# Reordering of the attention phase's per-unit schedule across the tensor, vector and GpSimd engines

A Trainium2 kernel in raw Bass, reviewed for correctness before it was run.

## The reference

~~~python
import numpy as np
import jax
import jax.numpy as jnp
def _softmax(x, axis=-1):
    return jax.nn.softmax(x, axis=axis)
def _gelu(x):
    return jax.nn.gelu(x, approximate=True)
def _silu(x):
    return jax.nn.silu(x)
def _sigmoid(x):
    return jax.nn.sigmoid(x)
def _layernorm(x, axis=-1, eps=1e-05):
    m = jnp.mean(x, axis=axis, keepdims=True)
    v = jnp.var(x, axis=axis, keepdims=True)
    return (x - m) / jnp.sqrt(v + eps)
def _scatter_add(tgt, idx, src, axis=0):
    return tgt.at[idx].add(src)
def _segment_sum(src, seg, n):
    return jax.ops.segment_sum(src, seg, n)
kernel_name = 'mk_prb_d1_jaxref_r8_8176f8'
def setup_inputs(seed: int=0):
    np.random.seed(seed)
    _w = jnp.asarray
    def _L0_attn_setup():
        import jax, jax.numpy as jnp
        import numpy as np
        B, S, D, H, DH = (4, 256, 128, 16, 64)
        SCALE = 1.0 / DH ** 0.5
        LN_EPS = 1e-05
        def _layer_norm(x, gamma, beta):
            mu = jnp.mean(x, axis=-1, keepdims=True)
            var = jnp.mean(jnp.square(x - mu), axis=-1, keepdims=True)
            return gamma * (x - mu) * jax.lax.rsqrt(var + LN_EPS) + beta
        key = jax.random.key(seed)
        ks = jax.random.split(key, 5)
        h = jax.random.normal(ks[0], (B, S, D), dtype=jnp.float32)
        Wq = SCALE * jax.random.normal(ks[1], (D, H * DH), dtype=jnp.float32)
        Wk = SCALE * jax.random.normal(ks[2], (D, H * DH), dtype=jnp.float32)
        Wv = SCALE * jax.random.normal(ks[3], (D, H * DH), dtype=jnp.float32)
        Wo = SCALE * jax.random.normal(ks[4], (H * DH, D), dtype=jnp.float32)
        gamma = jnp.ones((D,), dtype=jnp.float32)
        beta = jnp.zeros((D,), dtype=jnp.float32)
        return {'h': h, 'Wq': Wq, 'Wk': Wk, 'Wv': Wv, 'Wo': Wo, 'gamma': gamma, 'beta': beta}
    _L0_attn_in = _L0_attn_setup()
    def _L0_ffn_setup():
        import jax, jax.numpy as jnp
        import numpy as np
        D_MODEL, D_FF, N_EXPERTS, TOP_K = (128, 256, 8, 2)
        B, S = (2, 256)
        key = jax.random.key(seed)
        ks = jax.random.split(key, 6)
        sd = 1.0 / np.sqrt(D_MODEL)
        sf = 1.0 / np.sqrt(D_FF)
        return {'x': jax.random.normal(ks[0], (B, S, D_MODEL), jnp.float32), 'router_w': jax.random.normal(ks[1], (N_EXPERTS, D_MODEL), jnp.float32) * sd, 'gate_w': jax.random.normal(ks[2], (N_EXPERTS, D_MODEL, D_FF), jnp.float32) * sd, 'gate_b': jnp.zeros((N_EXPERTS, D_FF), jnp.float32), 'up_w': jax.random.normal(ks[3], (N_EXPERTS, D_MODEL, D_FF), jnp.float32) * sd, 'up_b': jnp.zeros((N_EXPERTS, D_FF), jnp.float32), 'down_w': jax.random.normal(ks[4], (N_EXPERTS, D_FF, D_MODEL), jnp.float32) * sf, 'down_b': jnp.zeros((N_EXPERTS, D_MODEL), jnp.float32)}
    _L0_ffn_in = _L0_ffn_setup()
    _d = {'L0_attn_h': _L0_attn_in['h'], 'L0_attn_Wq': _L0_attn_in['Wq'], 'L0_attn_Wk': _L0_attn_in['Wk'], 'L0_attn_Wv': _L0_attn_in['Wv'], 'L0_attn_Wo': _L0_attn_in['Wo'], 'L0_attn_gamma': _L0_attn_in['gamma'], 'L0_attn_beta': _L0_attn_in['beta'], 'L0_ffn_router_w': _L0_ffn_in['router_w'], 'L0_ffn_gate_w': _L0_ffn_in['gate_w'], 'L0_ffn_gate_b': _L0_ffn_in['gate_b'], 'L0_ffn_up_w': _L0_ffn_in['up_w'], 'L0_ffn_up_b': _L0_ffn_in['up_b'], 'L0_ffn_down_w': _L0_ffn_in['down_w'], 'L0_ffn_down_b': _L0_ffn_in['down_b']}
    _x0 = _d['L0_attn_h']
    _d['L0_attn_h'] = jax.random.normal(jax.random.fold_in(jax.random.key(seed), 1), (4, 512, 128), dtype=_x0.dtype)
    del _x0
    return _d
def reference(L0_attn_h, L0_attn_Wq, L0_attn_Wk, L0_attn_Wv, L0_attn_Wo, L0_attn_gamma, L0_attn_beta, L0_ffn_router_w, L0_ffn_gate_w, L0_ffn_gate_b, L0_ffn_up_w, L0_ffn_up_b, L0_ffn_down_w, L0_ffn_down_b):
    def _L0_attn_ref(h, Wq, Wk, Wv, Wo, gamma, beta):
        import jax, jax.numpy as jnp
        import numpy as np
        B, S, D, H, DH = (4, 256, 128, 16, 64)
        SCALE = 1.0 / DH ** 0.5
        LN_EPS = 1e-05
        def _layer_norm(x, gamma, beta):
            mu = jnp.mean(x, axis=-1, keepdims=True)
            var = jnp.mean(jnp.square(x - mu), axis=-1, keepdims=True)
            return gamma * (x - mu) * jax.lax.rsqrt(var + LN_EPS) + beta
        b, s, d = h.shape
        q = (h @ Wq).reshape(b, s, H, DH)
        k = (h @ Wk).reshape(b, s, H, DH)
        v = (h @ Wv).reshape(b, s, H, DH)
        scores = jnp.einsum('bind,bjnd->bijn', q, k) * SCALE
        probs = jax.nn.softmax(scores, axis=2)
        attn_vec = jnp.einsum('bijn,bjnd->bind', probs, v).reshape(b, s, H * DH)
        attn_out = attn_vec @ Wo
        return _layer_norm(h + attn_out, gamma, beta)
    def _L0_ffn_ref(x, router_w, gate_w, gate_b, up_w, up_b, down_w, down_b):
        import jax, jax.numpy as jnp
        import numpy as np
        D_MODEL, D_FF, N_EXPERTS, TOP_K = (128, 256, 8, 2)
        B, S = (2, 256)
        b, s, d = x.shape
        xf = x.reshape(b * s, d)
        n = xf.shape[0]
        router_logits = xf @ router_w.T
        probs = jax.nn.softmax(router_logits, axis=-1)
        topv, topi = jax.lax.top_k(probs, TOP_K)
        mask = jnp.zeros_like(probs).at[jnp.arange(n)[:, None], topi].set(1.0)
        probs = probs * mask
        probs = probs / (probs.sum(axis=-1, keepdims=True) + 1e-09)
        g = jnp.einsum('nd,edf->nef', xf, gate_w) + gate_b
        u = jnp.einsum('nd,edf->nef', xf, up_w) + up_b
        h = jax.nn.silu(g) * u
        expert_out = jnp.einsum('nef,efd->ned', h, down_w) + down_b
        y = jnp.einsum('ne,ned->nd', probs, expert_out)
        return y.reshape(b, s, d)
    x = L0_attn_h
    xn = _layernorm(x, axis=-1)
    x = x + _L0_attn_ref(xn, L0_attn_Wq, L0_attn_Wk, L0_attn_Wv, L0_attn_Wo, L0_attn_gamma, L0_attn_beta) + _L0_ffn_ref(xn, L0_ffn_router_w, L0_ffn_gate_w, L0_ffn_gate_b, L0_ffn_up_w, L0_ffn_up_b, L0_ffn_down_w, L0_ffn_down_b)
    return x
_drawn_inputs = setup_inputs
def setup_inputs(seed=0):
    import zlib
    import numpy as np
    out = dict(_drawn_inputs(seed))
    spreads = {'L0_attn_gamma': (1.0, 0.2),
     'L0_attn_beta': (0.0, 0.1),
     'L0_ffn_gate_b': (0.0, 0.339),
     'L0_ffn_up_b': (0.0, 0.336),
     'L0_ffn_down_b': (0.0, 0.1)}
    factors = {}
    for name, (base, spread) in spreads.items():
        noise = np.random.default_rng([zlib.crc32(name.encode()), seed]).standard_normal(out[name].shape)
        drawn = base * np.exp(spread * noise) if base else spread * noise
        out[name] = jnp.asarray(drawn.astype(out[name].dtype))
    for name, factor in factors.items():
        out[name] = (out[name] * factor).astype(out[name].dtype)
    return out
~~~

## The kernel before

This version passed the check below.

Parts that the change does not touch are left out, as marked.

~~~python
from contextlib import ExitStack
import concourse.bass as bass
from concourse import mybir
ALU = mybir.AluOpType
ACT = mybir.ActivationFunctionType
AX = mybir.AxisListType
F32 = mybir.dt.float32
F32R = mybir.dt.float32r
P = 128
B, S, D = 4, 512, 128
T = B * S
NT = T // P
TB = S // P
DH = 64
NP = 8
E = 8
F = 256
NF = F // P
EPS = 1e-5
SCALE = DH ** -0.5
def layer_kernel(nc: bass.Bass, x, wq, wk, wv, wo, gamma, beta, router_w,
                 gate_w, gate_b, up_w, up_b, down_w, down_b, out):
    xr = x.rearrange("b (t p) d -> p (b t) d", p=P)
    outr = out.rearrange("b (t p) d -> p (b t) d", p=P)
    with ExitStack() as ctx:
        def sb(stack, name, shape, dt=F32):
            return stack.enter_context(nc.sbuf_tensor(name, shape, dt))
        def sem(name):
            return ctx.enter_context(nc.semaphore(name))
# ... lines 30 to 40 left out
        psum = ctx.enter_context(nc.psum_tensor("psum", [P, 8, 512], F32))
# ... lines 42 to 161 left out
                    dve.wait_ge(xt_hi_ready, b + 1)
                    dve.wait_ge(xt_copied, b + 1)
                    dve.tensor_tensor(xt_lo[:, S * b:S * b + S], psum[:, bank_x + b, :],
                                      xt_hi[:, S * b:S * b + S].bitcast(F32), ALU.subtract)\
                       .then_inc(xt_lo_ready, 1)
                dve.wait_ge(rows_turned, 1)
                dve.tensor_copy(biast[:, :, :].rearrange("p a n -> p (a n)"), psum[:, bank_x, 0:2 * E * NF])\
                   .then_inc(rows_kept, 1)
                dve.tensor_copy(rwt[:, :], psum[:, bank_x, 64:64 + E]).then_inc(rows_kept, 1)
                dve.tensor_copy(gb[:, :, :].rearrange("p a n -> p (a n)"), psum[:, bank_x, 128:128 + 2 * D])\
                   .then_inc(rows_kept, 1)
                for t in range(NT):
                    dve.wait_ge(v_ready, 2 * t + 2)
                    dve.tensor_copy(v_all[:, t, 512:1024], psum[:, bank_v + 1 + 2 * (t % 2), :])\
                       .then_inc(v_kept_dve, 1)
                dve.wait_ge(logits_ready, 1)
                dve.tensor_copy(logit[:, :, :].rearrange("p t e -> p (t e)"), psum[:, bank_x, 0:NT * E])\
                   .then_inc(logits_kept, 1)
            @block.tensor
            def _(pe):
                pe.wait_ge(const_made, 3)
                for b in range(B):
                    for k in range(TB):
                        pe.wait_ge(xn_ready, TB * b + k + 1)
                        mm = pe.transpose(psum[:, bank_x + b, P * k:P * k + P], xn[:, TB * b + k, :], ident[:, :])
                    mm.then_inc(xt_turned, 1)
                pe.wait_ge(rows_loaded, 96)
                pe.wait_ge(xt_lo_ready, 1)
                n = 2 * E * NF
                pe.transpose(psum[:, bank_x, 0:n], bias_rows, ident[0:n, 0:n])
                pe.transpose(psum[:, bank_x, 64:64 + E], router_rows, ident[0:E, 0:E])
                for a in range(2):
                    mm = pe.matmul(psum[:, bank_x, 128 + D * a:128 + D * a + D], ones[0:1, :], grow[:, a, :],
                                   start=True, stop=True)
                mm.then_inc(rows_turned, 1)
                pe.wait_ge(wv_split, 2)
                for t in range(NT):
                    pe.wait_ge(xt_lo_ready, t // TB + 1)
                    for half in range(2):
                        if t >= 2:
                            pe.wait_ge((v_kept_act, v_kept_dve)[half], t - 1)
                        bank = psum[:, bank_v + half + 2 * (t % 2), :]
                        cols, tok = slice(512 * half, 512 * half + 512), slice(P * t, P * t + P)
                        pe.matmul(bank, xt_hi[:, tok], wv_hi[:, cols], start=True, stop=False)
                        pe.matmul(bank, xt_hi[:, tok], wv_lo[:, cols], start=False, stop=False)
                        pe.matmul(bank, xt_lo[:, tok], wv_hi[:, cols], start=False, stop=True).then_inc(v_ready, 1)
                pe.wait_ge(rows_kept, 3)
                for t in range(NT):
                    mm = pe.matmul(psum[:, bank_x, E * t:E * t + E], xt[:, P * t:P * t + P], rwt[:, :],
                                   start=True, stop=True)
                mm.then_inc(logits_ready, 1)
        attention_phase(nc, att, sb, sem, psum, ident, ones, xn, xt_hi, xt_lo, wqk, wo_sb, v_all,
                        wqk_hi, wqk_lo, w_split)
def reciprocal_root(dve, small, g, stat_step, step):
    dve.reciprocal(small[:, 2, g], small[:, 1, g]).then_inc(stat_step, 1)
    dve.wait_ge(stat_step, step + 1)
    dve.tensor_tensor(small[:, 3, g], small[:, 2, g], small[:, 2, g], ALU.mult).then_inc(stat_step, 1)
    dve.wait_ge(stat_step, step + 2)
    dve.tensor_tensor(small[:, 3, g], small[:, 3, g], small[:, 0, g], ALU.mult).then_inc(stat_step, 1)
    dve.wait_ge(stat_step, step + 3)
    dve.tensor_scalar(small[:, 3, g], small[:, 3, g], -0.5, 1.5, ALU.mult, ALU.add).then_inc(stat_step, 1)
    dve.wait_ge(stat_step, step + 4)
    dve.tensor_tensor(small[:, 2, g], small[:, 2, g], small[:, 3, g], ALU.mult).then_inc(stat_step, 1)
    dve.wait_ge(stat_step, step + 5)
    return step + 5
def attention_phase(nc, att, sb, sem, psum, ident, ones, xn, xt_hi, xt_lo, wqk, wo_sb, v_all,
                    wqk_hi, wqk_lo, w_split):
    k_stack = sb(att, "k_stack", [P, 2, 2, S], F32R)
    q_stack = sb(att, "q_stack", [P, 2, 2, S], F32R)
    k_ones = sb(att, "k_ones", [DH + 2, 2, 2, S], F32R)
    q_max = sb(att, "q_max", [DH + 2, 2, 2, S], F32R)
    v_pair = sb(att, "v_pair", [P, 2, TB, P])
    probs = sb(att, "probs", [P, 2, TB, 2, S])
    psums = sb(att, "psums", [P, 3, 2, S])
    o_norm = sb(att, "o_norm", [P, S])
    inv_den = sb(att, "inv_den", [P, S])
    guess = sb(att, "guess", [P, S])
    o_raw = sb(att, "o_raw", [P, 2, S])
    share = sb(att, "share", [P, S])
    q_top = sb(att, "q_top", [P, 2, 2 * TB])
    neg = sb(att, "neg", [2 * TB, 2, 2, P], F32R)
    sc_bank, mx_bank = 0, 4
    q_bank, k_bank = mx_bank, mx_bank + 1
    o_psum = psum[:, 6, :]
    den_psum = psum[:, 7, :]
    turned = psum[0:2 * TB, 7, 0:P]
    ones_set = sem("ones_set")
    qk_ready = sem("qk_ready")
    hi_ready = sem("hi_ready")
    copied = [sem(f"copied{par}") for par in range(2)]
    o_copied = sem("o_copied")
    lo_ready = sem("lo_ready")
    top_scores = sem("top_scores")
    top_ready = sem("top_ready")
    top_turned = sem("top_turned")
    neg_ready = sem("neg_ready")
    max_rows = sem("max_rows")
    scores_ready = sem("scores_ready")
    probs_ready = sem("probs_ready")
    v_copied = [sem(f"v_copied{par}") for par in range(2)]
    part_sums = sem("part_sums")
    sums_ready = sem("sums_ready")
    pv_done = sem("pv_done")
    den_ready = sem("den_ready")
    log_ready = sem("log_ready")
    guess_ready = sem("guess_ready")
    inv_ready = sem("inv_ready")
    o_ready = sem("o_ready")
    wo_ready = sem("wo_ready")
    share_copied = sem("share_copied")
    added = sem("added")
    LAST = NP * B - 1
    def after(pair, b, n):
        return not isinstance(pair, int) or 4 * pair + b >= n
    def walk(eng, unit):
        for b in range(B):
            unit(0, b, 2)
        with eng.Fori(1, NP - 1) as pair:
            for b in range(B):
                unit(pair, b, 2)
        for b in range(B):
            unit(NP - 1, b, min(2, B - 1 - b))
    def following(pair, b, by=1):
        return (pair, b + by) if b + by < B else (pair + 1, b + by - B)
    def preceding(pair, b, by=1):
        return (pair, b - by) if b >= by else (pair - 1, b - by + B)
    with ExitStack() as run:
        block = run.enter_context(nc.Block())
        @block.tensor
        def _(pe):
            def project(pair, b):
                u, tok = 4 * pair + b, slice(S * b, S * b + S)
                pe.wait_ge(w_split, 2 * (pair + 1))
                for which, bank in ((1, k_bank), (0, q_bank)):
                    o = psum[:, bank, :]
                    pe.matmul(o, wqk_hi[:, which, :], xt_hi[:, tok], start=True, stop=False)
                    pe.matmul(o, wqk_lo[:, which, :], xt_hi[:, tok], start=False, stop=False)
                    pe.matmul(o, wqk_hi[:, which, :], xt_lo[:, tok], start=False, stop=True).then_inc(qk_ready, 1)
            def scores_for_max(pair, b, js):
                u, par = 4 * pair + b, b % 2
                for j in js:
                    h, qt = j // TB, j % TB
                    if j == 0:
                        pe.wait_ge(lo_ready, 4 * u + 4)
                    if j >= 2:
                        pe.wait_ge(top_ready, 8 * u + j - 1)
                    pe.matmul(psum[:, mx_bank + j % 2, :], q_stack[0:DH, par, h, P * qt:P * qt + P],
                              k_ones[0:DH, par, h, :], start=True, stop=True).then_inc(top_scores, 1)
            def turn_max(pair, b):
                u, par = 4 * pair + b, b % 2
                pe.wait_ge(top_ready, 8 * u + 8)
                pe.transpose(turned, q_top[:, par, :], ident[:, :]).then_inc(top_turned, 1)
            def scores_stacked(u, par, kt):
                for h in range(2):
                    pe.matmul(psum[:, sc_bank + 2 * (kt % 2) + h, :], k_stack[:, par, h, P * kt:P * kt + P],
                              q_stack[:, par, h, :], start=True, stop=False)
            def scores_rest(u, par, kt):
                for h in range(2):
                    mm = pe.matmul(psum[:, sc_bank + 2 * (kt % 2) + h, :], k_ones[:, par, h, P * kt:P * kt + P],
                                   q_max[:, par, h, :], start=False, stop=True)
                mm.then_inc(scores_ready, 1)
            def values(u, par, kt):
                for h in range(2):
                    mm = pe.matmul(o_psum[DH * h:DH * h + DH, :], v_pair[:, par, kt, DH * h:DH * h + DH],
                                   probs[:, par, kt, h, :], start=(kt == 0), stop=(kt == TB - 1))
                if kt == TB - 1:
                    mm.then_inc(pv_done, 1)
            def denominators(u, u_par):
                pe.wait_ge(sums_ready, u + 1)
                for h in range(2):
                    mm = pe.matmul(den_psum[DH * h:DH * h + DH, :], ones[:, 0:DH], psums[:, u_par, h, :],
                                   start=True, stop=True)
                mm.then_inc(den_ready, 1)
            def output_share(pair, b):
                u, par = 4 * pair + b, b % 2
                pe.wait_ge(o_ready, u + 1)
                for t in range(TB):
                    mm = pe.matmul(o_psum[:, P * t:P * t + P], o_norm[:, P * t:P * t + P],
                                   wo_sb[:, pair, :], start=True, stop=True)
                mm.then_inc(wo_ready, 1)
            def unit(pair, b, left):
                u, par = 4 * pair + b, b % 2
                pe.wait_ge(copied[par], 16 * (u - par) + 32)
                scores_stacked(u, par, 0)
                scores_stacked(u, par, 1)
                if after(pair, b, 1):
                    pe.wait_ge(o_copied, u)
                if after(pair, b, 2):
                    output_share(*preceding(pair, b, 2))
                pe.wait_ge(max_rows, 32 * u + 32)
                scores_rest(u, par, 0)
                scores_rest(u, par, 1)
                if left:
                    scores_for_max(*following(pair, b), range(0, 2))
                if after(pair, b, 1):
                    denominators(u - 1, 1 - par)
                if left:
                    scores_for_max(*following(pair, b), range(2, 3))
                pe.wait_ge(probs_ready, 4 * u + 1)
                scores_stacked(u, par, 2)
                scores_rest(u, par, 2)
                if left:
                    scores_for_max(*following(pair, b), range(3, 4))
                pe.wait_ge(probs_ready, 4 * u + 2)
                scores_stacked(u, par, 3)
                scores_rest(u, par, 3)
                if left:
                    scores_for_max(*following(pair, b), range(4, 5))
                pe.wait_ge(v_copied[par], 8 * (u - par) + 16)
                if after(pair, b, 2):
                    pe.wait_ge(share_copied, u - 1)
                values(u, par, 0)
                if left:
                    scores_for_max(*following(pair, b), range(5, 6))
                values(u, par, 1)
                if left:
                    scores_for_max(*following(pair, b), range(6, 8))
                pe.wait_ge(probs_ready, 4 * u + 3)
                values(u, par, 2)
                if left:
                    turn_max(*following(pair, b))
                pe.wait_ge(probs_ready, 4 * u + 4)
                values(u, par, 3)
                if left > 1:
                    project(*following(pair, b, 2))
            project(0, 0)
            scores_for_max(0, 0, range(8))
            turn_max(0, 0)
            project(0, 1)
            walk(pe, unit)
            pe.wait_ge(o_copied, LAST + 1)
            output_share(NP - 1, B - 2)
            denominators(LAST, 1)
            pe.wait_ge(share_copied, LAST)
            output_share(NP - 1, B - 1)
        @block.scalar
        def _(act):
            def upper(pair, b):
                u, par = 4 * pair + b, b % 2
                act.wait_ge(qk_ready, 2 * u + 1)
                for h in range(2):
                    act.activation(k_ones[0:DH, par, h, :], psum[DH * h:DH * h + DH, k_bank, :], ACT.Copy)\
                       .then_inc(hi_ready, 1)
                act.wait_ge(qk_ready, 2 * u + 2)
                for h in range(2):
                    act.activation(q_stack[0:DH, par, h, :], psum[DH * h:DH * h + DH, q_bank, :], ACT.Copy)\
                       .then_inc(hi_ready, 1)
            def copy_output(u, par):
                act.wait_ge(pv_done, u + 1)
                act.activation(o_raw[:, par, :], o_psum, ACT.Copy).then_inc(o_copied, 1)
            def guess_inverse(u):
                act.wait_ge(den_ready, u + 1)
                act.activation(guess[:, :], den_psum, ACT.Ln).then_inc(log_ready, 1)
                act.wait_ge(log_ready, u + 1)
                act.activation(guess[:, :], guess[:, :], ACT.Exp, scale=-1.0).then_inc(guess_ready, 1)
            def copy_share(u, first):
                act.wait_ge(wo_ready, u + 1)
                if not first:
                    act.wait_ge(added, u)
                act.activation(share[:, :], o_psum, ACT.Copy).then_inc(share_copied, 1)
            def exponent(u, par, kt):
                act.wait_ge(scores_ready, 4 * u + kt + 1)
                act.activation(probs[:, par, kt, :, :], psum[:, sc_bank + 2 * (kt % 2):sc_bank + 2 * (kt % 2) + 2, :],
                               ACT.Exp, scale=SCALE).then_inc(probs_ready, 1)
            def unit(pair, b, left):
                u, par = 4 * pair + b, b % 2
                if after(pair, b, 2):
                    act.wait_ge(sums_ready, u - 1)
                exponent(u, par, 0)
                exponent(u, par, 1)
                if after(pair, b, 2):
                    copy_share(u - 2, not after(pair, b, 3))
                if after(pair, b, 1):
                    guess_inverse(u - 1)
                exponent(u, par, 2)
                exponent(u, par, 3)
                copy_output(u, par)
                if left > 1:
                    upper(*following(pair, b, 2))
            act.preload_act_table_set("natural_log_exp_and_others")
            upper(0, 0)
            upper(0, 1)
            walk(act, unit)
            copy_share(LAST - 1, False)
            guess_inverse(LAST)
            copy_share(LAST, False)
        @block.vector
        def _(dve):
            def lower(pair, b):
                u, par = 4 * pair + b, b % 2
                dve.wait_ge(hi_ready, 4 * u + 2)
                for h in range(2):
                    dve.tensor_tensor(k_stack[DH:P, par, h, :], psum[DH * h:DH * h + DH, k_bank, :],
                                      k_ones[0:DH, par, h, :].bitcast(F32), ALU.subtract).then_inc(lo_ready, 1)
                dve.wait_ge(hi_ready, 4 * u + 4)
                for h in range(2):
                    dve.tensor_tensor(q_max[0:DH, par, h, :], psum[DH * h:DH * h + DH, q_bank, :],
                                      q_stack[0:DH, par, h, :].bitcast(F32), ALU.subtract).then_inc(lo_ready, 1)
            def maxima(pair, b, js):
                u, par = 4 * pair + b, b % 2
                for j in js:
                    dve.wait_ge(top_scores, 8 * u + j + 1)
                    dve.tensor_reduce(q_top[:, par, j:j + 1], psum[:, mx_bank + j % 2, :], AX.X, ALU.max)\
                       .then_inc(top_ready, 1)
            def negate(pair, b):
                u, par = 4 * pair + b, b % 2
                dve.wait_ge(top_turned, u + 1)
                dve.tensor_scalar(neg[:, par, 0, :], turned, -1.0, None, ALU.mult).then_inc(neg_ready, 1)
                dve.wait_ge(neg_ready, 2 * u + 1)
                dve.scalar_tensor_tensor(out=neg[:, par, 1, :], in0=turned, scalar=-1.0,
                                         in1=neg[:, par, 0, :].bitcast(F32), op0=ALU.mult, op1=ALU.subtract)\
                   .then_inc(neg_ready, 1)
            def invert(u):
                dve.wait_ge(guess_ready, u + 1)
                dve.tensor_tensor(inv_den[:, :], den_psum, guess[:, :], ALU.mult).then_inc(inv_ready, 1)
                dve.wait_ge(inv_ready, 2 * u + 1)
                dve.scalar_tensor_tensor(out=inv_den[:, :], in0=inv_den[:, :], scalar=2.0, in1=guess[:, :],
                                         op0=ALU.subtract, op1=ALU.mult).then_inc(inv_ready, 1)
            def split_weights(pair, u):
                dve.wait_ge(qk_ready, 2 * u + 2)
                src = wqk[:, :, bass.ds(pair * P, P)]
                dve.tensor_copy(wqk_hi[:, :, :], src).then_inc(w_split, 1)
                dve.wait_ge(w_split, 2 * pair + 1)
                dve.tensor_tensor(wqk_lo[:, :, :], src, wqk_hi[:, :, :].bitcast(F32), ALU.subtract)\
                   .then_inc(w_split, 1)
            def unit(pair, b, left):
                u = 4 * pair + b
                if left:
                    maxima(*following(pair, b), range(4))
                if after(pair, b, 1):
                    invert(u - 1)
                if left:
                    maxima(*following(pair, b), range(4, 8))
                    negate(*following(pair, b))
                if left > 1:
                    lower(*following(pair, b, 2))
                if b == 1 and not (isinstance(pair, int) and pair == NP - 1):
                    split_weights(pair + 1, u + 2)
            dve.memset(k_ones[DH:DH + 2, :, :, :].rearrange("r a h s -> r (a h s)").bitcast(F32), 1.0)\
               .then_inc(ones_set, 1)
            lower(0, 0)
            maxima(0, 0, range(8))
            dve.wait_ge(ones_set, 1)
            negate(0, 0)
            lower(0, 1)
            walk(dve, unit)
            invert(LAST)
        @block.gpsimd
        def _(pool):
            def normalise(u, par):
                pool.wait_ge(o_copied, u + 1)
                pool.wait_ge(inv_ready, 2 * u + 2)
                pool.tensor_tensor(o_norm[:, :], o_raw[:, par, :], inv_den[:, :], ALU.mult).then_inc(o_ready, 1)
            def add_share(u, b, first):
                pool.wait_ge(share_copied, u + 1)
                if not first:
                    pool.wait_ge(added, u)
                total = xn[:, TB * b:TB * b + TB, :].rearrange("p t d -> p (t d)")
                pool.tensor_tensor(total, total, share[:, :], ALU.subtract).then_inc(added, 1)
            def unit(pair, b, left):
                u, par = 4 * pair + b, b % 2
                if after(pair, b, 2):
                    add_share(u - 2, (b + 2) % B, not after(pair, b, 3))
                pool.wait_ge(probs_ready, 4 * u + 2)
                if after(pair, b, 1):
                    pool.wait_ge(sums_ready, u)
                pool.tensor_tensor(psums[:, par, :, :], probs[:, par, 0, :, :], probs[:, par, 1, :, :], ALU.add)\
                    .then_inc(part_sums, 1)
                if after(pair, b, 1):
                    normalise(u - 1, 1 - par)
                pool.wait_ge(probs_ready, 4 * u + 4)
                pool.tensor_tensor(psums[:, 2, :, :], probs[:, par, 2, :, :], probs[:, par, 3, :, :], ALU.add)\
                    .then_inc(part_sums, 1)
                pool.wait_ge(part_sums, 2 * u + 2)
                pool.tensor_tensor(psums[:, par, :, :], psums[:, par, :, :], psums[:, 2, :, :], ALU.add)\
                    .then_inc(sums_ready, 1)
            walk(pool, unit)
            add_share(LAST - 1, B - 2, False)
            normalise(LAST, 1)
            add_share(LAST, B - 1, False)
        @block.sync
        def _(sp):
            def move_max(pair, b):
                u, par = 4 * pair + b, b % 2
                for part in range(2):
                    sp.wait_ge(neg_ready, 2 * u + part + 1)
                    row = q_max[DH + part:DH + part + 1, par, :, :].rearrange("r h (t q) -> r (h t) q", q=P)
                    sp.dma_start(row.bitcast(F32), neg[:, par, part, :].bitcast(F32)).then_inc(max_rows, 16)
            def copy_upper(pair, b):
                u, par = 4 * pair + b, b % 2
                sp.wait_ge(hi_ready, 4 * u + 2)
                sp.dma_start(k_stack[0:DH, par, :, :].bitcast(F32), k_ones[0:DH, par, :, :].bitcast(F32))\
                  .then_inc(copied[par], 16)
                sp.wait_ge(hi_ready, 4 * u + 4)
                sp.dma_start(q_stack[DH:P, par, :, :].bitcast(F32), q_stack[0:DH, par, :, :].bitcast(F32))\
                  .then_inc(copied[par], 16)
            def copy_v(pair, b):
                sp.dma_start(v_pair[:, b % 2, :, :], v_all[:, TB * b:TB * b + TB, bass.ds(pair * P, P)])\
                  .then_inc(v_copied[b % 2], 16)
            def unit(pair, b, left):
                if left and after(pair, b, 1):
                    sp.wait_ge(pv_done, 4 * pair + b)
                    copy_v(*following(pair, b))
                if left:
                    move_max(*following(pair, b))
                if left > 1:
                    copy_upper(*following(pair, b, 2))
            copy_upper(0, 0)
            copy_v(0, 0)
            copy_v(0, 1)
            move_max(0, 0)
            copy_upper(0, 1)
            walk(sp, unit)
def experts_phase(nc, sb, sem, psum, ident, ones, x_in, xn, xt_hi, xt_lo, gb, logit, biast, down_bias,
                  small, gate_w, up_w, down_w, outr):
    with ExitStack() as st:
        w_in = sb(st, "w_in", [P, 2, 2, F])
        w_hi = sb(st, "w_hi", [P, 2, 2, F], F32R)
        w_lo = sb(st, "w_lo", [P, 2, 2, F], F32R)
        wd = sb(st, "wd", [P, 2, NF, D])
        gated = sb(st, "gated", [P, 2, S])
        hid = sb(st, "hid", [P, 2, NF, S])
        bias_now = sb(st, "bias_now", [P, 2, 2, NF])
        y = sb(st, "y", [P, NT, D])
        prob = sb(st, "prob", [P, NT, E])
        rank = sb(st, "rank", [P, NT, E])
        above = sb(st, "above", [P, NT, E])
        probt = sb(st, "probt", [E, T])
        stats = sb(st, "stats2", [P, NT, 6])
        mv = sb(st, "mv2", [P, NT, 2])
        norm = sb(st, "norm", [P, NT, D])
        w_loaded = [sem(f"w_loaded{par}") for par in range(2)]
        w_parted = sem("w_parted")
        shifted = sem("shifted")
        exp_ready = sem("exp_ready")
        route_step = sem("route_step")
        prob_ready = sem("prob_ready")
        probt_turned = sem("probt_turned")
        probt_kept = sem("probt_kept")
        bias_set = sem("bias_set")
        bias_ready = sem("bias_ready")
        bias_kept = sem("bias_kept")
        gate_ready = sem("gate_ready")
        silu_ready = sem("silu_ready")
        hid_ready = sem("hid_ready")
        down_ready = sem("down_ready")
        y_added = sem("y_added")
        base_step = sem("base_step")
        base_var = sem("base_var")
        base_root = sem("base_root")
        out_ready = sem("out_ready")
        stored = sem("stored")
        gate_bank, down_bank = 0, 4
        block = st.enter_context(nc.Block())
        def experts(eng, expert):
            with eng.Fori(0, E // 2) as twice:
                for par in range(2):
                    expert(2 * twice + par, par)
        @block.sync
        def _(sp):
            def expert(e, par):
                sp.dma_start(w_in[:, par, 0, :], gate_w[bass.ds(e, 1), :, :].rearrange("e d f -> d (e f)"))\
                  .then_inc(w_loaded[par], 16)
                sp.dma_start(w_in[:, par, 1, :], up_w[bass.ds(e, 1), :, :].rearrange("e d f -> d (e f)"))\
                  .then_inc(w_loaded[par], 16)
                sp.dma_start(wd[:, par, :, :], down_w[bass.ds(e, 1), :, :].rearrange("e (c p) d -> p (e c) d", p=P))\
                  .then_inc(w_loaded[par], 16)
            expert(0, 0)
            expert(1, 1)
            with sp.Fori(1, E // 2) as twice:
                for par in range(2):
                    e = 2 * twice + par
                    sp.wait_ge(w_parted, 2 * e - 2)
                    sp.wait_ge(down_ready, 4 * e - 4)
                    expert(e, par)
            for b in range(B):
                sp.wait_ge(out_ready, b + 1)
                sp.dma_start(outr[:, TB * b:TB * b + TB, :], norm[:, TB * b:TB * b + TB, :]).then_inc(stored, 16)
            sp.wait_ge(stored, 16 * B)
        @block.gpsimd
        def _(pool):
            def split(twice, par, first):
                e = 2 * twice + par
                pool.wait_ge(w_loaded[par], 48 * twice + 48)
                if not first:
                    pool.wait_ge(gate_ready, 8 * e - 8)
                pool.tensor_tensor(w_hi[:, par, :, :], w_in[:, par, :, :],
                                   ones[:, 0:1].unsqueeze(2).to_broadcast([P, 2, F]), ALU.mult)\
                    .then_inc(w_parted, 1)
                pool.wait_ge(w_parted, 2 * e + 1)
                pool.tensor_tensor(w_lo[:, par, :, :], w_in[:, par, :, :], w_hi[:, par, :, :].bitcast(F32),
                                   ALU.subtract).then_inc(w_parted, 1)
            split(0, 0, True)
            split(0, 1, True)
            with pool.Fori(1, E // 2) as twice:
                for par in range(2):
                    split(twice, par, False)
        @block.tensor
        def _(pe):
            def gate_up(e, par, blk, c, first):
                step = 8 * e + 2 * blk + c
                if first and blk == 0:
                    pass
                else:
                    pe.wait_ge(hid_ready, step - 1)
                tok, f = slice(S * blk, S * blk + S), slice(P * c, P * c + P)
                for which in range(2):
                    o = psum[:, gate_bank + 2 * c + which, :]
                    pe.matmul(o, w_hi[:, par, which, f], xt_hi[:, tok], start=True, stop=False)
                    pe.matmul(o, w_lo[:, par, which, f], xt_hi[:, tok], start=False, stop=False)
                    mm = pe.matmul(o, w_hi[:, par, which, f], xt_lo[:, tok], start=False, stop=True)
                mm.then_inc(gate_ready, 1)
            def down(e, par, blk, first):
                n = 4 * e + blk
                pe.wait_ge(hid_ready, 2 * n + 2)
                if not (first and blk < 2):
                    pe.wait_ge(y_added, 4 * n - 4)
                for t in range(TB):
                    for c in range(NF):
                        mm = pe.matmul(psum[:, down_bank + blk % 2, P * t:P * t + P],
                                       hid[:, blk % 2, c, P * t:P * t + P], wd[:, par, c, :],
                                       start=(c == 0), stop=(c == NF - 1))
                mm.then_inc(down_ready, 1)
            def expert(e, par, first):
                pe.wait_ge(w_parted, 2 * e + 2)
                for blk in range(B):
                    for c in range(NF):
                        gate_up(e, par, blk, c, first)
                    if blk:
                        down(e, par, blk - 1, first)
                    elif not first:
                        down(e - 1, 1 - par, B - 1, False)
            expert(0, 0, True)
            pe.wait_ge(prob_ready, 1)
            for b in range(B):
                bank = 6 + b % 2
                if b >= 2:
                    pe.wait_ge(probt_kept, b - 1)
                for k in range(TB):
                    mm = pe.transpose(psum[0:E, bank, P * k:P * k + P], prob[:, TB * b + k, :], ident[:, :])
                mm.then_inc(probt_turned, 1)
            for b in range(B):
                bank = 6 + b % 2
                pe.wait_ge(probt_kept, B)
                if b >= 2:
                    pe.wait_ge(bias_kept, b - 1)
                for k in range(TB):
                    t = TB * b + k
                    mm = pe.matmul(psum[:, bank, P * k:P * k + P], probt[:, P * t:P * t + P], down_bias[:, :],
                                   start=True, stop=True)
                mm.then_inc(bias_ready, 1)
            expert(1, 1, False)
            with pe.Fori(1, E // 2) as twice:
                for par in range(2):
                    expert(2 * twice + par, par, False)
            down(E - 1, 1, B - 1, False)
        @block.scalar
        def _(act):
            act.wait_ge(base_var, 1)
            act.activation(small[:, 1, :], small[:, 0, :], ACT.Sqrt).then_inc(base_root, 1)
            act.wait_ge(shifted, 1)
            act.activation(prob[:, :, :], logit[:, :, :], ACT.Exp).then_inc(exp_ready, 1)
# ... lines 724 to 870 left out
_INS = ['L0_attn_h', 'L0_attn_Wq', 'L0_attn_Wk', 'L0_attn_Wv', 'L0_attn_Wo', 'L0_attn_gamma', 'L0_attn_beta',
        'L0_ffn_router_w', 'L0_ffn_gate_w', 'L0_ffn_gate_b', 'L0_ffn_up_w', 'L0_ffn_up_b', 'L0_ffn_down_w',
        'L0_ffn_down_b']
_OUTS = [((4, 512, 128), 'float32')]
def kernel(**inputs):
# ... lines 876 to 881 left out
    for name in _INS:
        a = _np.ascontiguousarray(inputs[name])
        arrays[f"in_{name}_dram"] = a
        args.append(nc.dram_tensor(f"in_{name}_dram", a.shape, _mybir.dt.from_np(a.dtype), kind="ExternalInput").ap())
    for i, (shape, dtype) in enumerate(_OUTS):
        dt = _mybir.dt.from_np(_np.dtype(dtype))
        args.append(nc.dram_tensor(f"out_{i}_dram", shape, dt, kind="ExternalOutput").ap())
# ... lines 889 to 893 left out
~~~

## The change

The change tightens the software pipeline of the attention phase. The tensor engine finishes the first two score blocks before it turns to the output share of an earlier unit. The next unit's maxima are computed, turned and negated earlier, so that `max_rows` is ready sooner. The vector engine moves the reciprocal of the denominators behind that chain, starts the low-part subtractions one head at a time, and GpSimd forms the probability sums before it normalises the preceding output.

~~~diff
--- before.py
+++ after.py
@@ -343,15 +343,15 @@
                 u, par = 4 * pair + b, b % 2
                 pe.wait_ge(copied[par], 16 * (u - par) + 32)
                 scores_stacked(u, par, 0)
                 scores_stacked(u, par, 1)
+                pe.wait_ge(max_rows, 32 * u + 32)
+                scores_rest(u, par, 0)
+                scores_rest(u, par, 1)
                 if after(pair, b, 1):
                     pe.wait_ge(o_copied, u)
                 if after(pair, b, 2):
                     output_share(*preceding(pair, b, 2))
-                pe.wait_ge(max_rows, 32 * u + 32)
-                scores_rest(u, par, 0)
-                scores_rest(u, par, 1)
                 if left:
                     scores_for_max(*following(pair, b), range(0, 2))
                 if after(pair, b, 1):
                     denominators(u - 1, 1 - par)
@@ -360,27 +360,25 @@
                 pe.wait_ge(probs_ready, 4 * u + 1)
                 scores_stacked(u, par, 2)
                 scores_rest(u, par, 2)
                 if left:
-                    scores_for_max(*following(pair, b), range(3, 4))
+                    scores_for_max(*following(pair, b), range(3, 5))
                 pe.wait_ge(probs_ready, 4 * u + 2)
                 scores_stacked(u, par, 3)
                 scores_rest(u, par, 3)
                 if left:
-                    scores_for_max(*following(pair, b), range(4, 5))
+                    scores_for_max(*following(pair, b), range(5, 7))
                 pe.wait_ge(v_copied[par], 8 * (u - par) + 16)
                 if after(pair, b, 2):
                     pe.wait_ge(share_copied, u - 1)
                 values(u, par, 0)
                 if left:
-                    scores_for_max(*following(pair, b), range(5, 6))
+                    scores_for_max(*following(pair, b), range(7, 8))
                 values(u, par, 1)
                 if left:
-                    scores_for_max(*following(pair, b), range(6, 8))
+                    turn_max(*following(pair, b))
                 pe.wait_ge(probs_ready, 4 * u + 3)
                 values(u, par, 2)
-                if left:
-                    turn_max(*following(pair, b))
                 pe.wait_ge(probs_ready, 4 * u + 4)
                 values(u, par, 3)
                 if left > 1:
                     project(*following(pair, b, 2))
@@ -448,14 +446,14 @@
         @block.vector
         def _(dve):
             def lower(pair, b):
                 u, par = 4 * pair + b, b % 2
-                dve.wait_ge(hi_ready, 4 * u + 2)
                 for h in range(2):
+                    dve.wait_ge(hi_ready, 4 * u + h + 1)
                     dve.tensor_tensor(k_stack[DH:P, par, h, :], psum[DH * h:DH * h + DH, k_bank, :],
                                       k_ones[0:DH, par, h, :].bitcast(F32), ALU.subtract).then_inc(lo_ready, 1)
-                dve.wait_ge(hi_ready, 4 * u + 4)
                 for h in range(2):
+                    dve.wait_ge(hi_ready, 4 * u + h + 3)
                     dve.tensor_tensor(q_max[0:DH, par, h, :], psum[DH * h:DH * h + DH, q_bank, :],
                                       q_stack[0:DH, par, h, :].bitcast(F32), ALU.subtract).then_inc(lo_ready, 1)
             def maxima(pair, b, js):
                 u, par = 4 * pair + b, b % 2
@@ -486,14 +484,12 @@
                    .then_inc(w_split, 1)
             def unit(pair, b, left):
                 u = 4 * pair + b
                 if left:
-                    maxima(*following(pair, b), range(4))
+                    maxima(*following(pair, b), range(8))
+                    negate(*following(pair, b))
                 if after(pair, b, 1):
                     invert(u - 1)
-                if left:
-                    maxima(*following(pair, b), range(4, 8))
-                    negate(*following(pair, b))
                 if left > 1:
                     lower(*following(pair, b, 2))
                 if b == 1 and not (isinstance(pair, int) and pair == NP - 1):
                     split_weights(pair + 1, u + 2)
@@ -526,16 +522,16 @@
                 if after(pair, b, 1):
                     pool.wait_ge(sums_ready, u)
                 pool.tensor_tensor(psums[:, par, :, :], probs[:, par, 0, :, :], probs[:, par, 1, :, :], ALU.add)\
                     .then_inc(part_sums, 1)
-                if after(pair, b, 1):
-                    normalise(u - 1, 1 - par)
                 pool.wait_ge(probs_ready, 4 * u + 4)
                 pool.tensor_tensor(psums[:, 2, :, :], probs[:, par, 2, :, :], probs[:, par, 3, :, :], ALU.add)\
                     .then_inc(part_sums, 1)
                 pool.wait_ge(part_sums, 2 * u + 2)
                 pool.tensor_tensor(psums[:, par, :, :], psums[:, par, :, :], psums[:, 2, :, :], ALU.add)\
                     .then_inc(sums_ready, 1)
+                if after(pair, b, 1):
+                    normalise(u - 1, 1 - par)
             walk(pool, unit)
             add_share(LAST - 1, B - 2, False)
             normalise(LAST, 1)
             add_share(LAST, B - 1, False)
~~~

## The check

The check is the build for the chip, then a run in the instruction-level simulator with its race detector on. The run must end, and the outputs must be finite and agree with the reference within bounds. The ways it can end:

A. it passes
B. a data race: two accesses to the same memory (SBUF, PSUM or DRAM) that nothing orders, a PSUM bank conflict among them
C. a semaphore race: a wait that different increments can meet, or an increment or clear that is not ordered with a wait and can change what the wait sees
D. deadlock or hang: instructions wait on each other for ever, whether the build finds the cycle, the simulator stops, or the run times out
E. NaN or inf turns up in an output or on the way
F. wrong values: finite, but they differ from the reference by more than the check allows
G. a read of memory that was never written or still holds another tile's data, or an access out of bounds
H. the build refuses the kernel: no space, an operand or instruction that the hardware rules do not allow, or a check of the builder such as low-precision accumulation
I. the chip stops the program with an error

## The review, before the run

**Bank 7, the least trusted place.** Two tensors share it: `den_psum = psum[:, 7, :]` and `turned = psum[0:2 * TB, 7, 0:P]`, which is partitions 0–7, columns 0–127. In PE unit u, `denominators(u - 1)` writes the bank and `turn_max(u+1)` overwrites that corner. Between the two, ScalarE must read the denominators (`ACT.Ln` in `guess_inverse(u - 1)`), and so must VectorE (first op of `invert(u - 1)`).

Before the change, two things held `turn_max` back:
- It stood behind `pe.wait_ge(probs_ready, 4 * u + 3)`. ScalarE runs `exponent(u, par, 2)` after `guess_inverse(u - 1)`, so that count proved Ln done.
- It waits for `top_ready >= 8(u+1)+8`, and VectorE ran `invert(u - 1)` before `maxima(..., range(4, 8))`, so that count proved the VectorE read done.

The change removes both. `turn_max` now follows `values(u, par, 1)`, and all eight maxima precede `invert`.

Take u = 1, the first unit with a denominator. Before `turn_max(0, 2)` PE has waited for:
- `copied`, `max_rows >= 64`, `o_copied >= 1`;
- `sums_ready >= 1`, `probs_ready >= 6`, `v_copied`;
- `lo_ready >= 12` and `top_ready >= 24`.

ScalarE's order in that unit is exponent 0, exponent 1, `guess_inverse(0)`, exponent 2. `probs_ready >= 6` covers only the two exponents before Ln. `lo_ready >= 12` reaches back to `upper(0, 2)`, in the preceding ScalarE unit. From u = 2, `share_copied >= u - 1` proves `copy_share(u - 2)`, which also comes before Ln. Nothing orders Ln's read of bank 7 against the transpose's write of the same bytes. That is a data race, and the two are also on the same bank and quadrant.

VectorE's read is ordered, but the wrong way round. `negate(u+1)` waits for `top_turned` and comes before `invert(u - 1)`. So `inv_den = den_psum * guess` reads top scores in partitions 0–7, columns 0–127. Even without a race report, head 0's first eight output channels are mis-normalised for the first 128 queries of nearly every unit.

**Checked and safe**
- `inv_den` reuse: `normalise(u-2)` now follows the `sums_ready` increment. PE still waits for `o_ready` in `output_share(u-2)` before `denominators(u-1)`, and the chain continues through `den_ready` and `guess_ready` to `invert(u-1)`.
- `o_norm`: `normalise(u-1)` needs `invert(u-1)`, which follows `denominators(u-1)`, which PE issues after `output_share(u-2)`.
- `o_raw` and `guess`: both reuses are protected by that same `o_ready` wait.
- Bank 7, next writer: `denominators(u-1)` follows `max_rows` (hence `negate(u)`) and `o_ready` (hence `invert(u-2)`).
- Banks 0–3: moving `scores_rest` ahead of `output_share` touches no shared bank. The start/stop order per bank is unchanged.
- Bank 6: `output_share` still waits for `o_copied`, and `values` still waits for `share_copied`.
- Banks 4 and 5: j = 0 to 7 are still each issued once. `project` still follows `turn_max`, whose `top_ready` wait covers all eight reductions.
- `lower`: `hi_ready` counts 4u+1 to 4u+4 match ScalarE's four increments in order. VectorE may read partitions 0–63 while ScalarE reads 64–127 of the same bank. Those are different quadrants, which the Trainium skill's PSUM page says do not collide.
- Deadlock: `negate(u+1)` needs PE only up to `turn_max`, and nothing ahead of that needs `invert(u-1)`. `normalise(u-1)` at the end of the GpSimd unit is needed only by PE unit u+1. No cycle was found.
- Semaphores: each changed wait has one incrementing engine and unchanged totals.
- Shapes, dtypes and allocations are unchanged.

A happens-before detector should report the Ln read against the transpose write in unit 1, before any output comparison. If it judged only actual overlap in time, the wrong denominators would fail the comparison instead.

Chances: A 2%, B 80%, C 2%, D 2%, E 1%, F 12%, G 1%, H 0%, I 0%.

Forecast: B

## The result

The version failed with a data race.

~~~text
PsumBankConflict: PSUM bank conflict (core 0): PE WRITE(psum) and the earlier Activation READ(psum) both use PSUM bank 7, partitions 0-31, and nothing orders them: the earlier instruction is Activation instruction #54 and engine PE is only synchronized with Activation instructions through #53. Two engines may not access one 2048-byte PSUM bank within the same 32-partition quadrant at the same time, reads included and whether or not their bytes overlap (here partitions 0-127 on Activation and 0-7 on PE): the bank is one single-ported RAM per partition and the hardware does not arbitrate. On trn2 the NEFF runs to completion and NRT reports TRAINIUM_NC_ERROR_TYPE_PSUM_COLLISION (NRT_EXEC_COMPLETED_WITH_ERR, code 1004), a colliding read can return corrupted data and a colliding Activation or DVE write is mostly dropped; measured for every pairing of a PE write, an Activation read or write and a DVE read or write in one block, clean across quadrants and across banks. Order the two with a semaphore wait, or put them on different banks. (neuron-cc's scheduler fences such pairs, in a pass concourse does not run; Tile serializes the accesses to each PSUM bank.)
Prior Instruction I-1514 : ACT Activation wait:S[den_ready]>=1 out=[dt.float32@guess_set:[[512, 128], [1, 512]]] in=[dt.float32@psum_set+3584:[[4096, 128], [1, 512]], 0, 1, 0] func=ActivationFunctionType.Ln  update:S[log_ready]++1
Current Instruction I-645 :  PE Matmult wait:S[top_ready]>=24 out=[dt.float32@psum_set+3584:[[4096, 8], [1, 128]]] in=[dt.float32@ident_set:[[128, 128], [1, 128]], dt.float32@q_top_set:[[16, 128], [1, 8]]] start_tensor_calc=True stop_tensor_calc=True is_transpose=True tile_size=(128, 32) tile_position=(0, 0)  update:S[top_turned]++1
~~~

## The repair

A later version passed the same check. Against the failing version:

~~~diff
--- before.py
+++ after.py
@@ -238,19 +238,19 @@
     guess = sb(att, "guess", [P, S])
     o_raw = sb(att, "o_raw", [P, 2, S])
     share = sb(att, "share", [P, S])
     q_top = sb(att, "q_top", [P, 2, 2 * TB])
     neg = sb(att, "neg", [2 * TB, 2, 2, P], F32R)
     sc_bank, mx_bank = 0, 4
     q_bank, k_bank = mx_bank, mx_bank + 1
     o_psum = psum[:, 6, :]
     den_psum = psum[:, 7, :]
-    turned = psum[0:2 * TB, 7, 0:P]
+    turned = psum[0:2 * TB, q_bank, 0:P]
     ones_set = sem("ones_set")
     qk_ready = sem("qk_ready")
     hi_ready = sem("hi_ready")
     copied = [sem(f"copied{par}") for par in range(2)]
     o_copied = sem("o_copied")
     lo_ready = sem("lo_ready")
     top_scores = sem("top_scores")
     top_ready = sem("top_ready")
     top_turned = sem("top_turned")
@@ -288,18 +288,22 @@
     with ExitStack() as run:
         block = run.enter_context(nc.Block())
         @block.tensor
         def _(pe):
             def project(pair, b):
                 u, tok = 4 * pair + b, slice(S * b, S * b + S)
                 pe.wait_ge(w_split, 2 * (pair + 1))
                 for which, bank in ((1, k_bank), (0, q_bank)):
                     o = psum[:, bank, :]
+                    if which == 0 and after(pair, b, 2):
+                        pe.wait_ge(neg_ready, 2 * u)
+                    elif which == 0 and after(pair, b, 1):
+                        pe.wait_ge(neg_ready, 2)
                     pe.matmul(o, wqk_hi[:, which, :], xt_hi[:, tok], start=True, stop=False)
                     pe.matmul(o, wqk_lo[:, which, :], xt_hi[:, tok], start=False, stop=False)
                     pe.matmul(o, wqk_hi[:, which, :], xt_lo[:, tok], start=False, stop=True).then_inc(qk_ready, 1)
             def scores_for_max(pair, b, js):
                 u, par = 4 * pair + b, b % 2
                 for j in js:
                     h, qt = j // TB, j % TB
                     if j == 0:
                         pe.wait_ge(lo_ready, 4 * u + 4)
~~~

## Which parts matter

Each of these was run through the same check:

- only the part of the repair at lines 247 to 247 (from `turned = psum[0:2 * TB, 7, 0:P]`) of the failing version: failed with a data race ("PsumBankConflict: PSUM bank conflict (core 0): DVE READ(psum) and the earlier PE WRITE(psum) both use PSUM bank 4, partitions 0-31, and nothing orders them: the earlier instruction is PE instruction #153 and engine DVE is only synchronized with PE instructions through #147. Two engines may not access one 2048-byte PSUM bank within the same 32-partition quadrant at the same time, reads included and whether or not their bytes overlap (here partitions 0-127 on PE and 0-7 on DVE): the bank is one single-ported RAM per partition and the hardware does not arbi")
- only the part of the repair at lines 297 to 297 (from `pe.matmul(o, wqk_hi[:, which, :], xt_hi[:, tok], start=True, stop=Fals`) of the failing version: failed with a data race, as before

## Why

**The fault.** In the failing version, two tensors share PSUM bank 7: `den_psum = psum[:, 7, :]` and `turned = psum[0:2 * TB, 7, 0:P]`, a corner of 8 partitions by 128 columns. In PE unit u, `denominators(u - 1)` fills the bank. `turn_max` of unit u+1 then writes the corner. ScalarE (`ACT.Ln`) and VectorE (the first op of `invert`) must read the denominators in between.

The old code guaranteed this in two ways:
- VectorE ran `invert(u - 1)` before `maxima(*following(pair, b), range(4, 8))`. The transpose's wait `top_ready, 8 * u + 8` therefore implied that `invert` had read the bank. It also implied that Ln had finished, because `invert` waits for `guess_ready`.
- PE called `turn_max` after `pe.wait_ge(probs_ready, 4 * u + 3)`. ScalarE issues that exponent after `guess_inverse`.

The change put all eight maxima and `negate` ahead of `invert`, and moved `turn_max` ahead of that `probs_ready` wait. Both guarantees went.

**The message.** `top_ready>=24` is 8·2 + 8, so the write is `turn_max` for unit 2, issued in PE unit 1. `den_ready>=1` on the Ln is `guess_inverse(0)`, in ScalarE unit 1. The last `probs_ready` count PE has waited for there is 4·1 + 2 = 6, the second exponent of unit 1. That exponent directly precedes the Ln in ScalarE's order. This fits "only synchronized with Activation instructions through #53" against a Ln at #54.

A second consequence lies behind the report. `negate` waits for `top_turned` and now precedes `invert` on VectorE, so in every unit where both run, `invert` reads a corner already overwritten with top scores; the last two denominators escape, because no transpose follows them. That order is fixed, so it is no race but a wrong value. The run stopped earlier and does not show it.

**The repair.** The line `turned = psum[0:2 * TB, q_bank, 0:P]` moves the transpose to bank 4, since `q_bank` equals `mx_bank`. In this phase bank 7 then holds only denominators, which cures both the Ln conflict and VectorE's late read. The transpose is safe in bank 4 because its `top_ready` wait covers all eight reductions.

Bank 4 is next written by `project`, in its second group. Nothing made that group wait for `negate`. The part run with only the moved line failed on this: DVE read against PE write, bank 4. The numbers can be counted out. The first phase issues 16 + 4 + 96 + 16 = 132 PE instructions, `project(0, 0)` six and `scores_for_max` eight, so `turn_max(0, 0)` is #147. The last query matmul of `project(0, 1)` is #153. Those are the two numbers printed.

The added `neg_ready` wait closes this. `negate` increments twice per unit, so `2 * u` means that units 0 to u−1 have been negated. The `elif` gives the same value, 2, for u = 1. The key group needs no wait because it uses bank 5.

The waits alone failed with a data race, as before, since `turned` stays in bank 7. Both parts are needed.

**Not involved.** The earlier `scores_rest`, the per-head `hi_ready` waits in `lower` and the later `normalise` are untouched by the repair, and the version with them passes.

**Not settled.** Restoring only VectorE's old order should also order both reads before the transpose. Restoring only PE's old order should order the Ln but leave VectorE reading the overwritten corner. Both were not run.

## On a chip

Yes. The Trainium skill's PSUM page says that a ScalarE read meeting a TensorE write in one bank and quadrant raises `PSUM_COLLISION`, ends with status 1004 and can return wrong data. By the code alone, `invert` would also read top scores in place of denominators in the shared corner, for all but the last two units, even when nothing overlaps in time; no chip run is shown.

## The review in hindsight

The review was right on the letter, the bank, the two engines and the unit. The deciding step was to list every wait that PE passes before `turn_max(0, 2)` and set it against ScalarE's order: "`probs_ready >= 6` covers only the two exponents before Ln." The tool stopped at exactly that boundary, one instruction short of the Ln. The review also closed two less direct routes, `lo_ready` and, for later units, `share_copied`, before concluding that nothing ordered the pair.

There is one small omission. Of the old `top_ready` wait the review says that it proved "the VectorE read done", and no more. In the old order that count also proved the Ln done, since `dve.wait_ge(guess_ready, u + 1)` stands at the head of `invert`. Seeing this would have shown that the VectorE move is the heavier half of the change, since undoing it alone should order both reads again. The verdict does not depend on it.

## What to carry to other kernels

When a reorder moves a call across a wait, list the other buffers that the wait was protecting by implication, especially where two tensors share one PSUM bank. Check every reader of the older contents: one may race with the new writer while another is ordered after it and reads the wrong data. When the repair moves a tensor to another bank, check that the moved tensor's writer waits for that bank's earlier readers, then find the bank's next writer and make it wait for every reader of the moved tensor; here the move without the wait failed with a new conflict.
